# A change to a kernel

A Trainium2 kernel in raw Bass. Each change is traced through the code before it is run; then its result is given, and at the end why.

## The inputs

From the reference program:

~~~python
kernel_name = 'mk_recurrent_d1_jaxref_r8_b58ba0'
_drawn_inputs = setup_inputs
def setup_inputs(seed: int=0):
    np.random.seed(seed)
    _w = jnp.asarray
    def _L0_attn_setup():
        import jax, jax.numpy as jnp
        import numpy as np
        EMBED_DIM = 256
        NUM_HEADS = 32
        HEAD_DIM = EMBED_DIM // NUM_HEADS
        BATCH = 2
        SEQ_LEN = 256
        key = jax.random.key(seed)
        ks = jax.random.split(key, 5)
        scale = 1.0 / np.sqrt(EMBED_DIM)
        x = jax.random.normal(ks[0], (BATCH, SEQ_LEN, EMBED_DIM), dtype=jnp.float32)
        Wq = jax.random.normal(ks[1], (EMBED_DIM, EMBED_DIM), dtype=jnp.float32) * scale
        Wk = jax.random.normal(ks[2], (EMBED_DIM, EMBED_DIM), dtype=jnp.float32) * scale
        Wv = jax.random.normal(ks[3], (EMBED_DIM, EMBED_DIM), dtype=jnp.float32) * scale
        Wo = jax.random.normal(ks[4], (EMBED_DIM, EMBED_DIM), dtype=jnp.float32) * scale
        return {'x': x, 'Wq': Wq, 'Wk': Wk, 'Wv': Wv, 'Wo': Wo}
    _L0_attn_in = _L0_attn_setup()
    def _L0_ffn_setup():
        import jax, jax.numpy as jnp
        import numpy as np
        N_GROUP = 8
        TOPK_GROUP = 3
        TOP_K = 6
        ROUTED_SCALE = 1.0
        key = jax.random.key(seed)
        ks = jax.random.split(key, 8)
        B, S, H, I, E = (2, 256, 256, 128, 32)
        SI = 2 * I
        s = 0.02
        return {'hidden_states': jax.random.normal(ks[0], (B, S, H), jnp.float32), 'gate_weight': jax.random.normal(ks[1], (E, H), jnp.float32) * s, 'w1': jax.random.normal(ks[2], (E, I, H), jnp.float32) * s, 'w2': jax.random.normal(ks[3], (E, H, I), jnp.float32) * s, 'w3': jax.random.normal(ks[4], (E, I, H), jnp.float32) * s, 'sw1': jax.random.normal(ks[5], (SI, H), jnp.float32) * s, 'sw2': jax.random.normal(ks[6], (H, SI), jnp.float32) * s, 'sw3': jax.random.normal(ks[7], (SI, H), jnp.float32) * s}
    _L0_ffn_in = _L0_ffn_setup()
    _d = {'L0_attn_x': _L0_attn_in['x'], 'L0_attn_Wq': _L0_attn_in['Wq'], 'L0_attn_Wk': _L0_attn_in['Wk'], 'L0_attn_Wv': _L0_attn_in['Wv'], 'L0_attn_Wo': _L0_attn_in['Wo'], 'L0_ffn_gate_weight': _L0_ffn_in['gate_weight'], 'L0_ffn_w1': _L0_ffn_in['w1'], 'L0_ffn_w2': _L0_ffn_in['w2'], 'L0_ffn_w3': _L0_ffn_in['w3'], 'L0_ffn_sw1': _L0_ffn_in['sw1'], 'L0_ffn_sw2': _L0_ffn_in['sw2'], 'L0_ffn_sw3': _L0_ffn_in['sw3']}
    _x0 = _d['L0_attn_x']
    _d['L0_attn_x'] = jax.random.normal(jax.random.fold_in(jax.random.key(seed), 1), (8, 512, 256), dtype=_x0.dtype)
    del _x0
    return _d
def setup_inputs(seed=0):
    import zlib
    import numpy as np
    out = dict(_drawn_inputs(seed))
    spreads = {}
    factors = {'L0_attn_Wq': 7.196,
     'L0_attn_Wk': 7.267,
     'L0_attn_Wv': 7.167,
     'L0_attn_Wo': 7.189,
     'L0_ffn_gate_weight': 8.0,
     'L0_ffn_w1': 8.0,
     'L0_ffn_w2': 8.0,
     'L0_ffn_w3': 8.0,
     'L0_ffn_sw1': 7.606,
     'L0_ffn_sw2': 7.551,
     'L0_ffn_sw3': 7.53}
    for name, (base, spread) in spreads.items():
        noise = np.random.default_rng([zlib.crc32(name.encode()), seed]).standard_normal(out[name].shape)
        drawn = base * np.exp(spread * noise) if base else spread * noise
        out[name] = jnp.asarray(drawn.astype(out[name].dtype))
    for name, factor in factors.items():
        out[name] = (out[name] * factor).astype(out[name].dtype)
    return out
~~~

## The kernel

This version passes the check below. Parts that the changes do not touch are left out, as marked.

~~~python
from contextlib import ExitStack
import numpy as np
import concourse.bass as bass
from concourse import mybir
ALU = mybir.AluOpType
# ... lines 6 to 12 stand in the diff
B, S, H = 8, 512, 256
T = B * S
TILES = T // P
TB = S // P
HC = H // P
E, I, SI = 32, 128, 256
GROUPS, TOP_GROUPS, TOP_K = 8, 3, 6
PER_GROUP = E // GROUPS
HEAD_DIM = 8
SCALE = 1.0 / float(np.sqrt(HEAD_DIM))
EPS = 1e-5
XN_RING = 3
# ... lines 25 to 83 stand in the diff
            return ctx.enter_context(nc.sbuf_tensor(name, shape, dt))
        def sem(name):
            return ctx.enter_context(nc.semaphore(name))
        def sems(name, n):
            return [sem(f"{name}{i}") for i in range(n)]
        slots_d = nc.dram_tensor("slots_d", [SLOTS, H], F32).ap()
        ysh_d = nc.dram_tensor("ysh_d", [T, H], F32).ap()
        table_d = nc.dram_tensor("table_d", [2 * P], I32).ap()
        x_b, ysh_b = (a.rearrange("(b t p) c -> b p t c", t=TB, p=P) for a in (x, ysh_d))
        x_t, ysh_t, out_t = (a.rearrange("(t p) c -> t p c", p=P) for a in (x, ysh_d, out))
        w_all = sb("w_all", [P, E * WEXP])
        s_all = sb("s_all", [P, TILES * H])
        places = {"at": 0}
        early = sb("early", [P, 9632])
# ... lines 98 to 102 left out
            return v.rearrange("p (c n) -> p c n", c=c)
# ... lines 104 to 114 stand in the diff
        tri = sb("tri", [P, P], BF16)
        ones = sb("ones", [P, P], BF16)
        work = sb("work", [P, 9 * 512 + 2 * 1024])
        def part(at, n, c=None):
            return chunks(work[:, at:at + n], c) if c else work[:, at:at + n]
        g_s, a_s, p_s, r_s, m_s = (part(512 * k, 512, HC) for k in range(5))
        silu_s = [part(2560 + 512 * k, 512) for k in range(2)]
        hT_s = part(3584, 1024, HC)
        y_s = [part(4608 + 1024 * k, 1024, TB) for k in range(2)]
# ... lines 124 to 148 stand in the diff
        expd = shifted
        cnt_et, inc_et, pos, wts = gt, eq, pref, scores
        by_rank = carve(BATCH_ROWS * E)
# ... lines 152 to 156 left out
        row1, row2, row3 = (sb(n, [P, TB]) for n in ("row1", "row2", "row3"))
        slot_at = sb("slot_at", [P, GATHERS], I32)
        wk = sb("wk", [P, GATHERS])
        first = sb("first", [P, E])
# ... lines 161 to 168 left out
        at = places["at"] - BATCH_ROWS * E - 5 * gfull - 7 * full
# ... lines 170 to 174 left out
        expert, expert_i = sb("expert", [P, 2]), sb("expert_i", [P, 2], I32)
        table = sb("table", [P, 2], I32)
        stats = sb("stats", [P, TB, 6])
        mv = sb("mv", [P, TB, 2])
        var, std, rough, newt, rstd = (sb(n, [P, TB]) for n in ("var", "std", "rough", "newt", "rstd"))
        ps = ctx.enter_context(nc.psum_tensor("ps", [P, 8, 512], F32))
        s_const = sem("s_const")
# ... lines 182 to 190 stand in the diff
        s_var = sem("s_var")
        s_warm = sem("s_warm")
        s_std = sem("s_std")
# ... lines 194 to 203 stand in the diff
        s_shift = sem("s_shift")
        s_exp = sem("s_exp")
        s_sel = sem("s_sel")
# ... lines 207 to 210 left out
        s_table = sem("s_table")
        s_table_d = sem("s_table_d")
        s_tables = sem("s_tables")
        s_pads = sems("s_pads", B)
        s_disp = sems("s_disp", XN_RING)
# ... lines 216 to 218 left out
        s_silu = sem("s_silu")
        s_h = sem("s_h")
# ... lines 221 to 223 left out
        s_at = sem("s_at")
        s_mx = sem("s_mx")
        s_nmx = sem("s_nmx")
# ... lines 227 to 237 stand in the diff
        def turned_half(v, n):
            return v[:, :, 2 * n * P:(2 * n + 2) * P]
        def turned_psum(n):
# ... lines 241 to 253 stand in the diff
        ENG = mybir.EngineType
        @block.sync
# ... lines 256 to 326 stand in the diff
        def _(pool):
            pool.memset(ident[:], 0.0).then_inc(s_const, 1)
# ... lines 329 to 341 left out
            for b in range(B):
# ... lines 343 to 345 left out
                for t in range(TB):
                    for k in range(TOP_K):
                        at = b * BATCH_ROWS + t * TOP_K + k
                        pool.indirect_dma_start(slots_d[:, :], bass.IndirectOffsetOnAxis(ap=slot_at[:, at:at + 1], axis=0),
                                                xn[b % XN_RING][:, t, :], None, bounds_check=SLOTS - 1,
                                                oob_is_err=False).then_inc(s_disp[b % XN_RING], 16)
            stored = 0
# ... lines 353 to 359 stand in the diff
                    if at >= RING:
                        pool.wait_ge(s_acc, at - RING + 1)
                    pool.indirect_dma_start(gath[:, at % RING, :], None, slots_d[:, :],
                                            bass.IndirectOffsetOnAxis(ap=slot_at[:, at:at + 1], axis=0),
                                            bounds_check=SLOTS - 1, oob_is_err=False).then_inc(s_gath[at % RING], 16)
# ... lines 365 to 372 stand in the diff
            def turned(b):
                for n in range(2):
                    act.wait_ge(s_xt_ps, b * 2 + n + 1)
                    act.activation(turned_half(xnT[b % 2], n), turned_psum(n), ACT.Copy).then_inc(s_xt, 1)
            def gate_scores(b):
                act.wait_ge(s_lg_ps, b + 1)
# ... lines 379 to 421 stand in the diff
                        act.wait_ge(s_ysh[b % 2], 16 * (b // 2))
                    act.wait_ge(s_y_ps, b * 2 + n + 1)
                    act.activation(y_s[b % 2][:, 2 * n:2 * n + 2, :],
                                   ps[:, 6 + n, :].rearrange("p (t c) -> p t c", c=H), ACT.Copy).then_inc(s_y, 1)
# ... lines 426 to 431 left out
                act.activation(m_s, chunks(ps[:, 1, :]), ACT.Copy).then_inc(s_m, 1)
                if not last:
                    gram(b + 1)
                for n in range(2):
                    act.wait_ge(s_at_ps, b * 2 + n + 1)
# ... lines 437 to 488 stand in the diff
            pe.wait_ge(s_gw, 16)
            def turn(b):
                for n in range(2):
                    pe.wait_ge(s_xn, b * TB + 2 * n + 2)
                    if n == 0 and b >= 2:
                        pe.wait_ge(s_at, b * 2 - 2)
                    elif n == 0 and b == 1:
                        pe.wait_ge(s_pos, 1)
                    for t in range(2):
                        for c in range(HC):
                            mm = pe.transpose(ps[:, 2 + n, (c * 2 + t) * P:(c * 2 + t + 1) * P],
                                              xn[b % XN_RING][:, 2 * n + t, c * P:(c + 1) * P], ident[:])
                    mm.then_inc(s_xt_ps, 1)
            def gate(b):
                if b >= 1:
                    pe.wait_ge(s_h, b * HC - 1)
                for t in range(TB):
                    if t % 2 == 0:
                        pe.wait_ge(s_xt, b * 2 + t // 2 + 1)
                    for c in range(HC):
                        mm = pe.matmul(ps[:, 4, t * E:(t + 1) * E], xnT[b % 2][:, c, t * P:(t + 1) * P],
                                       g_w[:, c, :], start=(c == 0), stop=(c == HC - 1))
                mm.then_inc(s_lg_ps, 1)
            def count(b):
                pe.wait_ge(s_sel, b + 1)
                pe.matmul(ps[:, count_bank(b), 0:full], ones[:], sel16[:], start=True, stop=True)
                pe.matmul(ps[:, count_bank(b), full:2 * full], tri[:], sel16[:], start=True, stop=True).then_inc(s_cnt, 1)
            def product(bank, lhs, rhs, done):
                for m in range(HC):
                    for k in range(HC):
# ... lines 519 to 530 stand in the diff
                    for k in range(HC):
                        at = (2 * n + t) * P
                        mm = pe.matmul(ps[:, bank + n, t * H:(t + 1) * H], lhs[:, k, at:at + P], rhs[:, k, :],
                                       start=(k == 0), stop=(k == HC - 1))
                mm.then_inc(done, 1)
            def gram(b, m):
                for t in range(TB):
                    mm = pe.matmul(ps[:, 0, m * H:(m + 1) * H], xn[b % XN_RING][:, t, m * P:(m + 1) * P],
                                   xn[b % XN_RING][:, t, :], start=(t == 0), stop=(t == TB - 1))
                mm.then_inc(s_g_ps, 1)
            def batch(b):
                last = b == B - 1
# ... lines 543 to 550 stand in the diff
                if b >= 1:
                    pe.wait_ge(s_m, b)
# ... lines 553 to 559 stand in the diff
                product(0, w_q, a_s, s_s_ps)
                if not last:
                    gate(b + 1)
                pe.wait_ge(s_h, b * HC + HC)
# ... lines 564 to 569 left out
                if not last:
                    gram(b + 1, 0)
# ... lines 572 to 580 stand in the diff
            turn(0)
            gate(0)
# ... lines 583 to 644 stand in the diff
                for t in range(TB):
# ... lines 646 to 648 left out
                dve.tensor_scalar(var[:], mv[:, :, 1], EPS, None, ALU.add).then_inc(s_var, 1)
# ... lines 650 to 667 left out
            def then(ins):
                links["n"] += 1
                ins.then_inc(s_chain, 1)
                dve.wait_ge(s_chain, links["n"])
# ... lines 672 to 677 left out
            def choose(vals, n, k, above, same, prefix, chosen, again):
# ... lines 679 to 688 left out
                then(dve.tensor_tensor(chosen, above, prefix, ALU.add))
            def route(b):
# ... lines 691 to 700 stand in the diff
                then(dve.tensor_tensor(by(scores, E), by(expd, E), spread(row3[:], E), ALU.mult))
# ... lines 702 to 757 left out
            def weigh(b):
# ... lines 759 to 762 left out
                dve.tensor_tensor(ranked, every_rank(pos), top8[:, :, 0:TOP_K].unsqueeze(3).to_broadcast(
                    [P, TB, TOP_K, E]), ALU.is_equal)
# ... lines 765 to 771 stand in the diff
            def finish_table():
# ... lines 773 to 793 stand in the diff
                dve.wait_ge(s_s_ps, b + 1)
                dve.tensor_reduce(mx[:], chunks(ps[:, 0, :]), AX_X, ALU.max).then_inc(s_mx, 1)
                dve.wait_ge(s_mx, b + 1)
                dve.tensor_scalar(nmx[:], mx[:], -SCALE, None, ALU.mult).then_inc(s_nmx, 1)
                dve.wait_ge(s_ex, b * HC + HC)
                dve.reciprocal(rinv[:], rsum[:]).then_inc(s_ri, 1)
                dve.wait_ge(s_ri, b + 1)
# ... lines 801 to 807 stand in the diff
                if b + 2 < B:
                    normal(b + 2)
# ... lines 810 to 819 stand in the diff
            dve.memset(first[:], 0.0)
            for v in (grown, moved):
# ... lines 822 to 879 stand in the diff
# ... lines 880 to 902 left out
~~~

## The check

Each version is built for the chip and then run in the instruction-level simulator with its race detector on. The run must end, and the outputs must be finite and agree with the reference within bounds. A version can fail by a data race, a semaphore race, a deadlock, NaN or inf, wrong values, a read of memory that it has not written, or a refusal by the build. The simulator fills memory that was never written with NaN and refuses most reads of bytes that still belong to an earlier tile.

## Change 1, to the kernel above

~~~diff
--- before.py
+++ after.py
@@ -6,7 +6,6 @@
 ACT = mybir.ActivationFunctionType
 F32 = mybir.dt.float32
 BF16 = mybir.dt.bfloat16
-F16 = mybir.dt.float16
 I32 = mybir.dt.int32
 AX_X = mybir.AxisListType.X
 P = 128
@@ -25,59 +24,23 @@
 BATCH_ROWS = TB * TOP_K
 WEXP = HC * 2 * I + H
 EB = E // B
-HALF = EB // 2
-X_UP, W_UP = 256.0, 64.0
-PARTS = ((0, 0), (0, 1), (1, 0))
 SLOT_TILES = T * TOP_K // P + E
-PAIRS, UNROLL = SLOT_TILES // 2, 6
-RING = 2 * UNROLL
+PAIRS, DEEP = SLOT_TILES // 2, 6
+RING = 2 * DEEP
+HELD = 12
 GATHERS = TILES * TOP_K
 GATHER_PAIRS = GATHERS // 2
-BEHIND = 4 * UNROLL
+BEHIND = 4 * DEEP
 SLOTS = SLOT_TILES * P
-class Item:
-    def __init__(self, round, c):
-        self.round, self.c = round, c
-        self.static = isinstance(round, int)
-        self.n = round * UNROLL + c
-        self.slot = c % UNROLL
-    def rounds(self, each, back=0):
-        return self.round * each + each * ((self.c - back) // UNROLL)
-    def behind(self, k):
-        return not self.static or self.n >= k
 def registers(nc, engine, table, at, n, most):
     return nc.values_load_multi_w_load_instructions(
         table[0:1, bass.ds(at, n)], engines=[engine], min_val=0, max_val=most,
         skip_runtime_bounds_check_because="the tables' entries are bounded where they are computed")[1]
-def staged(eng, stages, numbers=None):
-    first = min(-lead for _, lead, _ in stages) // UNROLL
-    last = -(-max(n - lead for _, lead, n in stages) // UNROLL)
-    def busy(r):
-        return [[0 <= r * UNROLL + c + lead < n for c in range(UNROLL)] for _, lead, n in stages]
-    def even(r):
-        return r >= 1 and all(all(b) or not any(b) for b in busy(r)) and all(
-            r * UNROLL + lead >= (UNROLL if lead > -BEHIND else 2 * UNROLL) for (_, lead, _), b in zip(stages, busy(r)) if any(b))
-    def one(round, r):
-        loaded = numbers(round, r) if numbers else None
-        for c in range(UNROLL):
-            for k, (stage, lead, _) in enumerate(stages):
-                if busy(r)[k][c]:
-                    item = Item(round, c + lead)
-                    if loaded:
-                        item.number = lambda h, at=c + lead: loaded[2 * at + h]
-                    stage(item)
-    r = first
-    while r < last:
-        same = r
-        while even(r) and same < last and even(same) and busy(same) == busy(r):
-            same += 1
-        if same - r >= 2:
-            with eng.Fori(r, same) as k:
-                one(k, r)
-            r = same
-        else:
-            one(r, r)
-            r += 1
+def in_steps(*stages):
+    for s in range(min(-lead for _, lead, _ in stages), max(n - lead for _, lead, n in stages)):
+        for stage, lead, n in stages:
+            if 0 <= s + lead < n:
+                stage(s + lead)
 def gated_attention_moe(nc, x, wq, wk_, wvT, wo, gwT, wexp, sw13T, sw2T, out):
     with ExitStack() as ctx:
         def sb(name, shape, dt=F32):
@@ -104,11 +67,7 @@
         xn = [chunks(carve(TB * H), TB) for _ in range(XN_RING)]
         xnT = [chunks(carve(HC * S)) for _ in range(2)]
         w_q, w_k, w_vT, w_o, sw2 = (chunks(carve(HC * H)) for _ in range(5))
-        raw_at = (2 * TB * H, 2 * HC * S + XN_RING * TB * H + 5 * HC * H)
-        raw_last = [early[:, at:at + HALF * WEXP].rearrange("p (e c) -> p e c", e=HALF) for at in raw_at]
-        sw13_raw = w_all[:, (E - 2) * WEXP:(E - 2) * WEXP + 2 * HC * SI]
-        sw13 = sb("sw13", [P, 2, 2, HC, SI], F16)
-        xnT16 = sb("xnT16", [P, 2, HC, S], F16)
+        sw13 = sb("sw13", [P, 2, HC, SI])
         g_w = sb("g_w", [P, HC, E])
         pad = sb("pad", [P, H])
         ident = sb("ident", [P, P])
@@ -124,25 +83,20 @@
         mx, nmx, rsum, rinv = (sb(n, [P, HC]) for n in ("mx", "nmx", "rsum", "rinv"))
         slot = part(0, RING * H, RING)
         at = RING * H
-        xT = [part(at + 2 * H * k, 2 * H).bitcast(F16).rearrange("p (s h c n) -> p s h c n", s=2, h=2, c=HC)
-              for k in range(2)]
-        at += 4 * H
+        xT = [part(at + 2 * H * k, 2 * H).rearrange("p (h c n) -> p h c n", h=2, c=HC) for k in range(2)]
         silu_e, h_e = ([part(at + (2 * n + k) * 2 * I, 2 * I, 2) for k in range(2)] for n in range(2))
         at += 8 * I
-        hT_e = [part(at + 2 * P * k, 2 * P).bitcast(F16).rearrange("p (s h n) -> p s h n", s=2, h=2) for k in range(2)]
+        hT_e = [part(at + 2 * P * k, 2 * P, 2) for k in range(2)]
         at += 4 * P
         g_l = [part(at + H * k, H) for k in range(2)]
         assert at + 2 * H <= work.shape[1]
         gath = early[:, 0:RING * H].rearrange("p (k c) -> p k c", k=RING)
-        at = raw_at[0] + HALF * WEXP
-        w_off = early[0:1, at:at + SLOT_TILES].bitcast(I32)
-        assert RING * H <= at and at + SLOT_TILES <= XN_RING * TB * H + HC * S
-        at = XN_RING * TB * H + HC * S
-        y_e = early[:, at:at + RING * H].rearrange("p (k c) -> p k c", k=UNROLL)
+        w_off = sb("w_off", [1, 2 * P], I32)
+        at = RING * H
+        y_e = early[:, at:at + RING * H].rearrange("p (k c) -> p k c", k=DEEP)
         at += RING * H
         x_l, ysh_l, o_l = ([early[:, at + (2 * n + k) * H:at + (2 * n + k + 1) * H] for k in range(2)] for n in range(3))
-        assert at + 6 * H <= places["at"] + HALF * WEXP
-        w16 = w_all[:].bitcast(F16)
+        assert at + 6 * H <= places["at"]
         full, gfull = TB * E, TB * GROUPS
         logits, shifted, scores, masked, gt, eq, pref, sel = (carve(full) for _ in range(8))
         gs, ggt, geq, gpref, gsel = (carve(gfull) for _ in range(5))
@@ -182,9 +136,6 @@
         s_w = sem("s_w")
         s_gw = sem("s_gw")
         s_wexp = sem("s_wexp")
-        s_wlast = sem("s_wlast")
-        s_whi = sem("s_whi")
-        s_wlo = sem("s_wlo")
         s_x = sems("s_x", B)
         s_stats = sem("s_stats")
         s_ln = sem("s_ln")
@@ -194,10 +145,7 @@
         s_xn = sem("s_xn")
         s_xt_ps = sem("s_xt_ps")
         s_xt = sem("s_xt")
-        s_xthi = sem("s_xthi")
-        s_xtlo = sem("s_xtlo")
-        s_sw_raw = sem("s_sw_raw")
-        s_swhi, s_swlo = sem("s_swhi"), sem("s_swlo")
+        s_sw13 = sem("s_sw13")
         s_lg_ps = sem("s_lg_ps")
         s_lg = sem("s_lg")
         s_chain = sem("s_chain")
@@ -227,11 +175,10 @@
         s_ex = sem("s_ex")
         s_ri = sem("s_ri")
         s_ysh = sems("s_ysh", 2)
-        s_slot = sems("s_slot", UNROLL)
+        s_slot = sems("s_slot", DEEP)
         s_eT_ps, s_eab_ps, s_ehT_ps, s_ey_ps = (sem(n) for n in ("s_eT_ps", "s_eab_ps", "s_ehT_ps", "s_ey_ps"))
-        s_eThi, s_eT, s_esilu, s_eh = (sem(n) for n in ("s_eThi", "s_eT", "s_esilu", "s_eh"))
-        s_ehThi, s_ehT, s_ey = (sem(n) for n in ("s_ehThi", "s_ehT", "s_ey"))
-        s_store = sems("s_store", UNROLL)
+        s_eT, s_esilu, s_eh, s_ehT, s_ey = (sem(n) for n in ("s_eT", "s_esilu", "s_eh", "s_ehT", "s_ey"))
+        s_store = sems("s_store", DEEP)
         s_gath = sems("s_gath", RING)
         s_xl, s_yshl, s_out = (sems(n, 2) for n in ("s_xl", "s_yshl", "s_out"))
         s_acc, s_gate, s_sg, s_o = (sem(n) for n in ("s_acc", "s_gate", "s_sg", "s_o"))
@@ -241,13 +188,8 @@
             return chunks(ps[:, 2 + n, :])
         def count_bank(b):
             return 2 if b == 0 else 5
-        def weights_of(b, low):
-            return w16[:, b * (EB * 2 * WEXP):(b + 1) * (EB * 2 * WEXP)].rearrange(
-                "p (e c) -> p e c", e=EB)[:, :, low * WEXP:(low + 1) * WEXP]
-        def raw_weights(b):
-            return w_all[:, (b + 1) * (EB * WEXP):(b + 2) * (EB * WEXP)].rearrange("p (e c) -> p e c", e=EB)
         def up(p):
-            return ps[:, 2 + p.slot % 2, :].rearrange("p (h w n) -> p h w n", h=2, w=2)
+            return ps[:, 2 + p % 2, :].rearrange("p (h w n) -> p h w n", h=2, w=2)
         def rows_of(b):
             return s_all[:, b * TB * H:(b + 1) * TB * H]
         block = ctx.enter_context(nc.Block())
@@ -256,71 +198,60 @@
         def _(sp):
             def load_x(b):
                 sp.dma_start(rows_of(b).rearrange("p (t c) -> p t c", c=H), x_b[b]).then_inc(s_x[b], 16)
-            def load_rest():
-                for dst, src in ((w_k, wk_), (w_q, wq), (sw2, sw2T), (w_o, wo), (w_vT, wvT)):
-                    sp.dma_start(dst, src.rearrange("(c p) n -> p c n", p=P)).then_inc(s_w, 16)
-                for b in range(2, B):
-                    load_x(b)
             for b in range(2):
                 load_x(b)
+            for dst, src in ((w_k, wk_), (w_q, wq), (sw2, sw2T), (w_o, wo), (w_vT, wvT)):
+                sp.dma_start(dst, src.rearrange("(c p) n -> p c n", p=P)).then_inc(s_w, 16)
             sp.wait_ge(s_const, 2)
             at = 0
             for b in range(B):
                 to = (b + 1) * BATCH_ROWS + E
+                if b >= 2:
+                    sp.wait_ge(s_sel, b - 1)
+                    load_x(b)
                 sp.dma_start(slots_d[at * P:to * P].rearrange("(n p) c -> p n c", p=P),
                              pad[:].unsqueeze(1).to_broadcast([P, to - at, H])).then_inc(s_pads[b], 16)
                 at = to
-                if b == 0:
-                    load_rest()
             sp.wait_ge(s_table, 1)
-            sp.wait_ge(s_disp[2], 16 * BATCH_ROWS * 2)
-            sp.wait_ge(s_at, 2 * (B - 1))
-            for k in range(2):
-                at = ((B - 1) * EB + k * HALF) * WEXP
-                sp.dma_start(raw_last[k], wexp[:, at:at + HALF * WEXP].rearrange("p (e c) -> p e c", e=HALF)).then_inc(
-                    s_wlast, 16)
             with nc.allow_non_contiguous_dma(reason="a small table"):
                 sp.dma_start(table_d.rearrange("(c p) -> p c", p=P), table[:]).then_inc(s_table_d, 16)
             sp.wait_ge(s_table_d, 16)
-            sp.dma_start(w_off, table_d[0:SLOT_TILES].unsqueeze(0)).then_inc(s_tables, 16)
-            sp.wait_ge(s_tables, 16)
+            sp.dma_start(w_off[:], table_d.unsqueeze(0)).then_inc(s_tables, 16)
             for k, n in enumerate((3, 3, 2)):
                 sp.wait_ge(s_disp[k], 16 * BATCH_ROWS * n)
             sp.wait_ge(s_at, 2 * B)
             for k in range(2):
                 sp.wait_ge(s_ysh[k], 16 * (B // 2))
-            sp.wait_ge(s_wlo, B + 1)
             def rows_of_pair(p):
-                return slots_d[bass.ds(p.n * (2 * P), 2 * P), :].rearrange("(h p) c -> p h c", p=P)
+                return slots_d[p * (2 * P):(p + 1) * (2 * P), :].rearrange("(h p) c -> p h c", p=P)
             def load_slots(p):
-                if p.behind(UNROLL):
-                    sp.wait_ge(s_eT_ps, p.n - UNROLL + 1)
-                sp.dma_start(slot[:, 2 * p.slot:2 * p.slot + 2, :], rows_of_pair(p)).then_inc(s_slot[p.slot], 16)
+                k = p % DEEP
+                if p >= DEEP:
+                    sp.wait_ge(s_eT_ps, p - DEEP + 1)
+                sp.dma_start(slot[:, 2 * k:2 * k + 2, :], rows_of_pair(p)).then_inc(s_slot[k], 16)
             def store_y(p):
-                sp.wait_ge(s_ey, p.n + 1)
-                sp.dma_start(rows_of_pair(p), y_e[:, p.slot, :].rearrange("p (h c) -> p h c", h=2)).then_inc(
-                    s_store[p.slot], 16)
-            def token_tile(q):
-                return q.round * 2 + (q.c // 3), (q.c // 3) % 2
+                sp.wait_ge(s_ey, p + 1)
+                sp.dma_start(rows_of_pair(p), y_e[:, p % DEEP, :].rearrange("p (h c) -> p h c", h=2)).then_inc(
+                    s_store[p % DEEP], 16)
             def load_shared(q):
-                if q.slot % 3 == 2:
-                    t, k = token_tile(q)
-                    if q.behind(2 * 3):
+                if q % 3 == 2:
+                    t = q // 3
+                    if t >= 2:
                         sp.wait_ge(s_acc, t * TOP_K - 2 * TOP_K + 1)
-                    sp.dma_start(ysh_l[k], ysh_t[t] if q.static else ysh_d[bass.ds(t * P, P), :]).then_inc(s_yshl[k], 16)
+                    sp.dma_start(ysh_l[t % 2], ysh_t[t]).then_inc(s_yshl[t % 2], 16)
             def load_x_again(q):
-                if q.slot % 3 == 0:
-                    t, k = token_tile(q)
-                    if q.behind(2 * 3):
+                if q % 3 == 0:
+                    t = q // 3
+                    if t >= 2:
                         sp.wait_ge(s_o, t - 1)
-                    sp.dma_start(x_l[k], x_t[t] if q.static else x[bass.ds(t * P, P), :]).then_inc(s_xl[k], 16)
+                    sp.dma_start(x_l[t % 2], x_t[t]).then_inc(s_xl[t % 2], 16)
             def store_out(q):
-                if q.slot % 3 == 0:
-                    t, k = token_tile(q)
+                if q % 3 == 0:
+                    t = q // 3
                     sp.wait_ge(s_o, t + 1)
-                    sp.dma_start(out_t[t] if q.static else out[bass.ds(t * P, P), :], o_l[k]).then_inc(s_out[k], 16)
-            staged(sp, [(store_y, -2, PAIRS), (load_slots, UNROLL, PAIRS), (load_shared, -BEHIND + UNROLL, GATHER_PAIRS),
-                        (load_x_again, -BEHIND, GATHER_PAIRS), (store_out, -BEHIND - UNROLL, GATHER_PAIRS)])
+                    sp.dma_start(out_t[t], o_l[t % 2]).then_inc(s_out[t % 2], 16)
+            in_steps((store_y, -2, PAIRS), (load_slots, DEEP, PAIRS), (load_shared, -BEHIND + DEEP, GATHER_PAIRS),
+                     (load_x_again, -BEHIND, GATHER_PAIRS), (store_out, -BEHIND - DEEP, GATHER_PAIRS))
             for k in range(2):
                 sp.wait_ge(s_out[k], 16 * (TILES // 2))
         @block.gpsimd
@@ -353,7 +284,7 @@
             for t in range(TILES):
                 complete = min(-(-((t + 1) * TOP_K + E - 1) // 2), PAIRS)
                 for pair in range(stored, complete):
-                    pool.wait_ge(s_store[pair % UNROLL], 16 * (pair // UNROLL + 1))
+                    pool.wait_ge(s_store[pair % DEEP], 16 * (pair // DEEP + 1))
                 stored = complete
                 for k in range(TOP_K):
                     at = t * TOP_K + k
@@ -365,8 +296,7 @@
         @block.scalar
         def _(act):
             act.dma_start(g_w[:], gwT.rearrange("(c p) n -> p c n", p=P)).then_inc(s_gw, 16)
-            act.dma_start(sw13_raw.rearrange("p (w c n) -> p w c n", w=2, c=HC),
-                          sw13T.rearrange("w (c p) n -> p w c n", p=P)).then_inc(s_sw_raw, 16)
+            act.dma_start(sw13[:], sw13T.rearrange("w (c p) n -> p w c n", p=P)).then_inc(s_sw13, 16)
             def root(b):
                 act.wait_ge(s_var, b + 1)
                 act.activation(std[:], var[:], ACT.Sqrt).then_inc(s_std, 1)
@@ -379,43 +309,27 @@
                 if b >= 1:
                     act.wait_ge(s_shift, b)
                 act.activation(logits, ps[:, 4, 0:full], ACT.Copy).then_inc(s_lg, 1)
-                for n in range(2):
-                    act.activation(turned_half(xnT16[:, 0], n), turned_psum(n), ACT.Copy, scale=X_UP).then_inc(s_xthi, 1)
                 act.wait_ge(s_shift, b + 1)
                 act.activation(expd, shifted, ACT.Exp).then_inc(s_exp, 1)
-            def high_weights(b):
-                act.wait_ge(s_wexp, b * 16 + 16)
-                if b >= 1:
-                    act.wait_ge(s_wlo, b)
-                act.activation(weights_of(b, 0), raw_weights(b), ACT.Copy, scale=W_UP).then_inc(s_whi, 1)
-            def high_weights_last():
-                act.wait_ge(s_wlast, 32)
-                act.wait_ge(s_wlo, B - 1)
-                for k in range(2):
-                    act.activation(weights_of(B - 1, 0)[:, k * HALF:(k + 1) * HALF], raw_last[k], ACT.Copy,
-                                   scale=W_UP).then_inc(s_whi, 1)
             def gram(b):
                 act.wait_ge(s_g_ps, b * HC + HC)
                 act.activation(g_s, chunks(ps[:, 0, :]), ACT.Copy).then_inc(s_g, 1)
             def batch(b):
                 last = b == B - 1
-                if not last:
-                    act.dma_start(w_all[:, (b + 1) * (EB * WEXP):(b + 2) * (EB * WEXP)],
-                                  wexp[:, b * (EB * WEXP):(b + 1) * (EB * WEXP)]).then_inc(s_wexp, 16)
+                act.dma_start(w_all[:, b * (EB * WEXP):(b + 1) * (EB * WEXP)],
+                              wexp[:, b * (EB * WEXP):(b + 1) * (EB * WEXP)]).then_inc(s_wexp, 16)
                 act.wait_ge(s_a_ps, b + 1)
                 act.activation(a_s, chunks(ps[:, 1, :]), ACT.Copy).then_inc(s_a, 1)
                 for m in range(HC):
                     act.wait_ge(s_ab_ps, b * HC + m + 1)
-                    act.activation(silu_s[m], ps[:, 4 + 2 * m, :], ACT.Silu, scale=1.0 / (X_UP * W_UP)).then_inc(s_silu, 1)
+                    act.activation(silu_s[m], ps[:, 4 + 2 * m, :], ACT.Silu).then_inc(s_silu, 1)
                 if not last:
                     turned(b + 1)
                 act.wait_ge(s_nmx, b + 1)
                 for c in range(HC):
                     act.activation(p_s[:, c, :], ps[:, 0, c * H:(c + 1) * H], ACT.Exp, bias=nmx[:, c:c + 1],
                                    scale=SCALE, accum_out=rsum[:, c:c + 1]).then_inc(s_ex, 1)
-                if last:
-                    high_weights_last()
-                else:
+                if not last:
                     gate_scores(b + 1)
                 for n in range(2):
                     if n == 0 and b >= 2:
@@ -437,52 +351,39 @@
                     act.activation(rows_of(b)[:, n * 2 * H:(n + 1) * 2 * H], ps[:, 2 + n, :], ACT.Copy).then_inc(s_at, 1)
                 if b + 2 < B:
                     root(b + 2)
-                if not last:
-                    high_weights(b)
             act.wait_ge(s_const, 2)
             act.activation(std[:, 0:1], pad[:, 0:1], ACT.Sqrt).then_inc(s_warm, 1)
             act.wait_ge(s_warm, 1)
             root(0)
-            act.wait_ge(s_sw_raw, 16)
-            act.activation(sw13[:, 0].rearrange("p w c n -> p (w c n)"), sw13_raw, ACT.Copy, scale=W_UP).then_inc(s_swhi, 1)
             turned(0)
             root(1)
             gate_scores(0)
             gram(0)
             for b in range(B):
                 batch(b)
-            def high_rows(p):
-                if p.behind(2):
-                    act.wait_ge(s_eab_ps, p.n - 1)
-                act.wait_ge(s_eT_ps, p.n + 1)
-                act.activation(xT[p.slot % 2][:, 0].rearrange("p h c n -> p (h c n)"), ps[:, 0, :], ACT.Copy,
-                               scale=X_UP).then_inc(s_eThi, 1)
+            def turned_rows(p):
+                if p >= 2:
+                    act.wait_ge(s_eab_ps, p - 1)
+                act.wait_ge(s_eT_ps, p + 1)
+                act.activation(xT[p % 2].rearrange("p h c n -> p (h c n)"), ps[:, 0, :], ACT.Copy).then_inc(s_eT, 1)
             def silu(p):
-                if p.behind(2):
-                    act.wait_ge(s_eh, p.n - 1)
-                act.wait_ge(s_eab_ps, p.n + 1)
-                act.activation(silu_e[p.slot % 2], up(p)[:, :, 0, :], ACT.Silu,
-                               scale=1.0 / (X_UP * W_UP)).then_inc(s_esilu, 1)
+                if p >= 2:
+                    act.wait_ge(s_eh, p - 1)
+                act.wait_ge(s_eab_ps, p + 1)
+                act.activation(silu_e[p % 2], up(p)[:, :, 0, :], ACT.Silu).then_inc(s_esilu, 1)
             def gate(q):
-                if q.slot % 3 == 2:
-                    t = q.round * 2 + q.c // 3
-                    if q.behind(2 * 3):
+                if q % 3 == 2:
+                    t = q // 3
+                    if t >= 2:
                         act.wait_ge(s_o, t - 1)
                     act.wait_ge(s_acc, t * TOP_K + TOP_K)
-                    act.activation(g_l[(q.c // 3) % 2], ps[:, 1, 0:H], ACT.Silu).then_inc(s_gate, 1)
-            def turned_hidden(p):
-                if p.behind(2):
-                    act.wait_ge(s_ey_ps, p.n - 1)
-                act.wait_ge(s_ehT_ps, p.n + 1)
-                act.activation(hT_e[p.slot % 2][:, 0].rearrange("p h n -> p (h n)"), ps[:, 4 + p.slot % 2, 0:2 * P],
-                               ACT.Copy).then_inc(s_ehThi, 1)
+                    act.activation(g_l[t % 2], ps[:, 1, 0:H], ACT.Silu).then_inc(s_gate, 1)
             def evict(p):
-                if p.behind(UNROLL):
-                    act.wait_ge(s_store[p.slot], p.rounds(16))
-                act.wait_ge(s_ey_ps, p.n + 1)
-                act.activation(y_e[:, p.slot, :], ps[:, 6 + p.slot % 2, :], ACT.Copy).then_inc(s_ey, 1)
-            staged(act, [(high_rows, 2, PAIRS), (silu, 1, PAIRS), (gate, -BEHIND, GATHER_PAIRS), (turned_hidden, 0, PAIRS),
-                         (evict, -1, PAIRS)])
+                if p >= DEEP:
+                    act.wait_ge(s_store[p % DEEP], p // DEEP * 16)
+                act.wait_ge(s_ey_ps, p + 1)
+                act.activation(y_e[:, p % DEEP, :], ps[:, 6 + p % 2, :], ACT.Copy).then_inc(s_ey, 1)
+            in_steps((turned_rows, 2, PAIRS), (silu, 1, PAIRS), (gate, -BEHIND, GATHER_PAIRS), (evict, -1, PAIRS))
         @block.tensor
         def _(pe):
             pe.wait_ge(s_const, 13)
@@ -519,12 +420,11 @@
                         mm = pe.matmul(ps[:, bank, m * H:(m + 1) * H], lhs[:, k, m * P:(m + 1) * P], rhs[:, k, :],
                                        start=(k == 0), stop=(k == HC - 1))
                 mm.then_inc(done, 1)
-            def shared_up(m):
+            def shared_up(b, m):
                 for w in range(2):
-                    for n, (w_low, x_low) in enumerate(PARTS):
-                        for k in range(HC):
-                            mm = pe.matmul(ps[:, 4 + 2 * m + w, :], sw13[:, w_low, w, k, m * P:(m + 1) * P],
-                                           xnT16[:, x_low, k, :], start=(n == 0 and k == 0), stop=(n == 2 and k == HC - 1))
+                    for k in range(HC):
+                        mm = pe.matmul(ps[:, 4 + 2 * m + w, :], sw13[:, w, k, m * P:(m + 1) * P],
+                                       xnT[b % 2][:, k, :], start=(k == 0), stop=(k == HC - 1))
                 mm.then_inc(s_ab_ps, 1)
             def half_by_tile(n, bank, lhs, rhs, done):
                 for t in range(2):
@@ -543,8 +443,8 @@
                 pe.wait_ge(s_lg, b + 1)
                 if b >= 1:
                     pe.wait_ge(s_pos, b + 1)
-                pe.wait_ge(s_xtlo, b * 2 + 2)
-                shared_up(0)
+                pe.wait_ge(s_xt, b * 2 + 2)
+                shared_up(b, 0)
                 if b == 0:
                     count(b)
                 pe.wait_ge(s_g, b + 1)
@@ -553,7 +453,7 @@
                 product(1, g_s, w_k, s_a_ps)
                 if b >= 1:
                     pe.wait_ge(s_y, b * 2)
-                shared_up(1)
+                shared_up(b, 1)
                 if not last:
                     turn(b + 1)
                 pe.wait_ge(s_a, b + 1)
@@ -572,9 +472,7 @@
                     gram(b + 1, 1)
                     count(b + 1)
                 pe.wait_ge(s_m, b + 1)
-                if not last:
-                    pe.wait_ge(s_xtlo, b * 2 + 4)
-                else:
+                if last:
                     pe.wait_ge(s_at, b * 2)
                 for n in range(2):
                     half_by_tile(n, 2, xnT[b % 2], m_s, s_at_ps)
@@ -583,62 +481,60 @@
             for m in range(HC):
                 gram(0, m)
             pe.wait_ge(s_w, 16 * 5)
-            pe.wait_ge(s_swlo, 1)
+            pe.wait_ge(s_sw13, 16)
             for b in range(B):
                 batch(b)
             pe.wait_ge(s_tables, 16)
-            pe.wait_ge(s_wlo, B + 1)
+            pe.wait_ge(s_wexp, 16 * B)
             pe.wait_ge(s_at, 2 * B)
             pe.wait_ge(s_y, 2 * B)
+            at_weights = {}
+            def hold(p):
+                if p % HELD == 0:
+                    lo, hi = 2 * max(p - 3, 0), 2 * min(p + HELD, PAIRS)
+                    at_weights.update(zip(range(lo, hi), registers(nc, ENG.PE, w_off, lo, hi - lo, (E - 1) * WEXP)))
             def turn_rows(p):
-                if p.behind(1):
-                    pe.wait_ge(s_eT, p.n)
-                pe.wait_ge(s_slot[p.slot], p.rounds(16) + 16)
+                if p >= 1:
+                    pe.wait_ge(s_eT, p)
+                pe.wait_ge(s_slot[p % DEEP], p // DEEP * 16 + 16)
                 for h in range(2):
                     for c in range(HC):
                         mm = pe.transpose(ps[:, 0, (h * HC + c) * P:(h * HC + c + 1) * P],
-                                          slot[:, 2 * p.slot + h, c * P:(c + 1) * P], ident[:])
+                                          slot[:, 2 * (p % DEEP) + h, c * P:(c + 1) * P], ident[:])
                 mm.then_inc(s_eT_ps, 1)
             def hidden(p):
-                pe.wait_ge(s_eT, p.n + 1)
-                if p.behind(2):
-                    pe.wait_ge(s_eh, p.n - 1)
+                hold(p)
+                pe.wait_ge(s_eT, p + 1)
+                if p >= 2:
+                    pe.wait_ge(s_eh, p - 1)
                 for h in range(2):
-                    for n, (x_low, w_low) in enumerate(PARTS):
-                        for k in range(HC):
-                            mm = pe.matmul(ps[:, 2 + p.slot % 2, h * 2 * I:(h + 1) * 2 * I], xT[p.slot % 2][:, x_low, h, k, :],
-                                           w16[:, bass.ds(p.number(h) + w_low * WEXP + k * 2 * I, 2 * I)],
-                                           start=(n == 0 and k == 0), stop=(n == 2 and k == HC - 1))
+                    for k in range(HC):
+                        mm = pe.matmul(ps[:, 2 + p % 2, h * 2 * I:(h + 1) * 2 * I], xT[p % 2][:, h, k, :],
+                                       w_all[:, bass.ds(at_weights[2 * p + h] + k * 2 * I, 2 * I)],
+                                       start=(k == 0), stop=(k == HC - 1))
                 mm.then_inc(s_eab_ps, 1)
             def turn_hidden(p):
-                pe.wait_ge(s_eh, p.n + 1)
-                if p.behind(2):
-                    pe.wait_ge(s_ehT, p.n - 1)
+                pe.wait_ge(s_eh, p + 1)
+                if p >= 2:
+                    pe.wait_ge(s_ehT, p - 1)
                 for h in range(2):
-                    mm = pe.transpose(ps[:, 4 + p.slot % 2, h * P:(h + 1) * P], h_e[p.slot % 2][:, h, :], ident[:])
+                    mm = pe.transpose(ps[:, 4 + p % 2, h * P:(h + 1) * P], h_e[p % 2][:, h, :], ident[:])
                 mm.then_inc(s_ehT_ps, 1)
             def expert_out(p):
-                pe.wait_ge(s_ehT, p.n + 1)
-                if p.behind(2):
-                    pe.wait_ge(s_ey, p.n - 1)
+                pe.wait_ge(s_ehT, p + 1)
+                if p >= 2:
+                    pe.wait_ge(s_ey, p - 1)
                 for h in range(2):
-                    for n, (h_low, w_low) in enumerate(PARTS):
-                        mm = pe.matmul(ps[:, 6 + p.slot % 2, h * H:(h + 1) * H], hT_e[p.slot % 2][:, h_low, h, :],
-                                       w16[:, bass.ds(p.number(h) + w_low * WEXP + HC * 2 * I, H)],
-                                       start=(n == 0), stop=(n == 2))
+                    mm = pe.matmul(ps[:, 6 + p % 2, h * H:(h + 1) * H], hT_e[p % 2][:, h, :],
+                                   w_all[:, bass.ds(at_weights[2 * p + h] + HC * 2 * I, H)], start=True, stop=True)
                 mm.then_inc(s_ey_ps, 1)
-            def offsets(round, r):
-                lo, hi = (min(max(UNROLL * r + e, 0), PAIRS) for e in (-1, UNROLL + 2))
-                if lo >= hi:
-                    return {}
-                at = registers(nc, ENG.PE, w_off, round * RING + 2 * (lo - UNROLL * r), 2 * (hi - lo), (E - 1) * 2 * WEXP)
-                return {2 * (lo - UNROLL * r) + k: v for k, v in enumerate(at)}
-            staged(pe, [(turn_hidden, 0, PAIRS), (expert_out, -1, PAIRS), (turn_rows, 3, PAIRS), (hidden, 2, PAIRS)], offsets)
+            in_steps((turn_hidden, 0, PAIRS), (expert_out, -1, PAIRS), (turn_rows, 3, PAIRS), (hidden, 2, PAIRS))
         @block.vector
         def _(dve):
             LN_STEPS = 8
             def normal(b):
                 base = b * LN_STEPS
+                dve.wait_ge(s_x[b], 16)
                 for t in range(TB):
                     dve.bn_stats(stats[:, t, :], rows_of(b)[:, t * H:(t + 1) * H]).then_inc(s_stats, 1)
                 dve.wait_ge(s_stats, b * TB + TB)
@@ -691,10 +587,6 @@
                 dve.wait_ge(s_lg, b + 1)
                 then(dve.tensor_reduce(row1[:], by(logits, E), AX_X, ALU.max))
                 dve.tensor_tensor(by(shifted, E), by(logits, E), spread(row1[:], E), ALU.subtract).then_inc(s_shift, 1)
-                for n in range(2):
-                    dve.wait_ge(s_xthi, b * 2 + n + 1)
-                    dve.scalar_tensor_tensor(turned_half(xnT16[:, 1], n), turned_psum(n), X_UP, turned_half(xnT16[:, 0], n),
-                                             ALU.mult, ALU.subtract).then_inc(s_xtlo, 1)
                 dve.wait_ge(s_exp, b + 1)
                 then(dve.tensor_reduce(row2[:], by(expd, E), AX_X, ALU.add))
                 then(dve.reciprocal(row3[:], row2[:]))
@@ -765,7 +657,7 @@
                 then(dve.tensor_tensor(wts, masked, sel, ALU.mult))
                 dve.tensor_reduce(row1[:], by(wts, E), AX_X, ALU.add)
                 then(dve.tensor_tensor(ranked, ranked, every_rank(wts), ALU.mult))
-                then(dve.tensor_scalar(row2[:], row1[:], 1e-20, W_UP, ALU.add, ALU.mult))
+                then(dve.tensor_scalar(row2[:], row1[:], 1e-20, None, ALU.add))
                 dve.reciprocal(row3[:], row2[:])
                 then(dve.tensor_reduce(to, by(by_rank, E), AX_X, ALU.add))
                 then(dve.tensor_tensor(by(to, TOP_K), by(to, TOP_K), spread(row3[:], TOP_K), ALU.mult))
@@ -773,21 +665,10 @@
                 then(dve.tensor_copy(expert_i[:], expert[:]))
                 then(dve.tensor_scalar(expert_i[:], expert_i[:], E - 1, None, ALU.bitwise_and))
                 then(dve.tensor_copy(expert[:], expert_i[:]))
-                dve.tensor_scalar(table[:], expert[:], float(2 * WEXP), None, ALU.mult).then_inc(s_table, 1)
+                dve.tensor_scalar(table[:], expert[:], float(WEXP), None, ALU.mult).then_inc(s_table, 1)
             def hidden(b, m):
                 dve.wait_ge(s_silu, b * HC + m + 1)
-                dve.scalar_tensor_tensor(hT_s[:, m, :], ps[:, 5 + 2 * m, :], 1.0 / (X_UP * W_UP), silu_s[m],
-                                         ALU.mult, ALU.mult).then_inc(s_h, 1)
-            def low_weights(b):
-                dve.wait_ge(s_whi, b + 1)
-                dve.scalar_tensor_tensor(weights_of(b, 1), raw_weights(b), W_UP, weights_of(b, 0),
-                                         ALU.mult, ALU.subtract).then_inc(s_wlo, 1)
-            def low_weights_last():
-                for k in range(2):
-                    dve.wait_ge(s_whi, B + k)
-                    dve.scalar_tensor_tensor(weights_of(B - 1, 1)[:, k * HALF:(k + 1) * HALF], raw_last[k], W_UP,
-                                             weights_of(B - 1, 0)[:, k * HALF:(k + 1) * HALF],
-                                             ALU.mult, ALU.subtract).then_inc(s_wlo, 1)
+                dve.tensor_tensor(hT_s[:, m, :], ps[:, 5 + 2 * m, :], silu_s[m], ALU.mult).then_inc(s_h, 1)
             def batch(b):
                 hidden(b, 0)
                 hidden(b, 1)
@@ -801,7 +682,6 @@
                 for c in range(HC):
                     dve.tensor_scalar(p_s[:, c, :], p_s[:, c, :], rinv[:, c:c + 1], None, ALU.mult).then_inc(s_p, 1)
                 if b == B - 1:
-                    low_weights_last()
                     return
                 route(b + 1)
                 place(b + 1)
@@ -810,10 +690,7 @@
                 weigh(b + 1)
                 if b + 2 == B:
                     finish_table()
-                low_weights(b)
-            dve.wait_ge(s_x[0], 16)
             normal(0)
-            dve.wait_ge(s_x[1], 16)
             normal(1)
             dve.wait_ge(s_const, 13)
             dve.tensor_copy(tile_row[:], tile_i[:])
@@ -822,58 +699,46 @@
                 dve.memset(v[:, :, 0:1], 0.0)
             dve.memset(steps[:, 0:1], 0.0)
             then(dve.memset(expert[:], 0.0))
-            dve.wait_ge(s_swhi, 1)
-            dve.scalar_tensor_tensor(sw13[:, 1].rearrange("p w c n -> p (w c n)"), sw13_raw, W_UP,
-                                     sw13[:, 0].rearrange("p w c n -> p (w c n)"), ALU.mult, ALU.subtract).then_inc(s_swlo, 1)
             route(0)
             place(0)
             weigh(0)
-            for c in range(2, B):
-                dve.wait_ge(s_x[c], 16)
             for b in range(B):
                 batch(b)
             def sums(q):
-                t = q.round * 2 + q.c // 3
-                if q.slot % 3 == 0:
-                    if q.behind(3):
+                t, k = q // 3, q // 3 % 2
+                if q % 3 == 0:
+                    if t >= 1:
                         dve.wait_ge(s_gate, t)
-                    dve.wait_ge(s_yshl[(q.c // 3) % 2], q.round * 16 + 16 * (q.c // 6) + 16)
-                for h in range(2):
-                    k = 2 * q.slot + h
-                    at = 2 * q.n + h
-                    so_far = ysh_l[(q.c // 3) % 2] if q.slot % 3 == 0 and h == 0 else ps[:, 1, 0:H]
-                    if q.behind(1) or h:
+                    dve.wait_ge(s_yshl[k], 16 * (t // 2) + 16)
+                for at in (2 * q, 2 * q + 1):
+                    if at >= 1:
                         dve.wait_ge(s_acc, at)
-                    dve.wait_ge(s_gath[k], q.rounds(16) + 16)
-                    dve.scalar_tensor_tensor(ps[:, 1, 0:H], gath[:, k, :], wk[:, bass.ds(at, 1)], so_far,
-                                             ALU.mult, ALU.add).then_inc(s_acc, 1)
-                if q.slot % 3 == 1 and q.behind(3):
-                    finish(t - 1, (q.c // 3 - 1) % 2, q.round * 16 + 16 * ((q.c - 3) // 6), q.behind(9))
-            def finish(t, k, before, reused):
+                    dve.wait_ge(s_gath[at % RING], 16 * (at // RING) + 16)
+                    dve.scalar_tensor_tensor(ps[:, 1, 0:H], gath[:, at % RING, :], wk[:, at:at + 1],
+                                             ysh_l[k] if at % TOP_K == 0 else ps[:, 1, 0:H], ALU.mult, ALU.add).then_inc(s_acc, 1)
+                if q % 3 == 1 and t >= 1:
+                    finish(t - 1)
+            def finish(t):
+                k = t % 2
                 dve.wait_ge(s_gate, t + 1)
-                dve.tensor_tensor(g_l[k], g_l[k], s_all[:, bass.ds(t * H, H)], ALU.mult).then_inc(s_sg, 1)
+                dve.tensor_tensor(g_l[k], g_l[k], s_all[:, t * H:(t + 1) * H], ALU.mult).then_inc(s_sg, 1)
                 dve.wait_ge(s_sg, t + 1)
-                dve.wait_ge(s_xl[k], before + 16)
-                if reused:
-                    dve.wait_ge(s_out[k], before)
+                dve.wait_ge(s_xl[k], 16 * (t // 2) + 16)
+                if t >= 2:
+                    dve.wait_ge(s_out[k], 16 * (t // 2))
                 dve.tensor_tensor(o_l[k], g_l[k], x_l[k], ALU.add).then_inc(s_o, 1)
-            def low_rows(p):
-                dve.wait_ge(s_eThi, p.n + 1)
-                dve.scalar_tensor_tensor(xT[p.slot % 2][:, 1].rearrange("p h c n -> p (h c n)"), ps[:, 0, :], X_UP,
-                                         xT[p.slot % 2][:, 0].rearrange("p h c n -> p (h c n)"),
-                                         ALU.mult, ALU.subtract).then_inc(s_eT, 1)
             def hidden_rows(p):
-                dve.wait_ge(s_esilu, p.n + 1)
-                if p.behind(2):
-                    dve.wait_ge(s_ehT_ps, p.n - 1)
-                dve.scalar_tensor_tensor(h_e[p.slot % 2], up(p)[:, :, 1, :], 1.0 / (X_UP * W_UP),
-                                         silu_e[p.slot % 2], ALU.mult, ALU.mult).then_inc(s_eh, 1)
-            def low_hidden(p):
-                dve.wait_ge(s_ehThi, p.n + 1)
-                dve.tensor_tensor(hT_e[p.slot % 2][:, 1].rearrange("p h n -> p (h n)"), ps[:, 4 + p.slot % 2, 0:2 * P],
-                                  hT_e[p.slot % 2][:, 0].rearrange("p h n -> p (h n)"), ALU.subtract).then_inc(s_ehT, 1)
-            staged(dve, [(sums, -BEHIND, GATHER_PAIRS), (low_rows, 2, PAIRS), (hidden_rows, 1, PAIRS), (low_hidden, 0, PAIRS)])
-            finish(TILES - 1, (TILES - 1) % 2, 16 * ((TILES - 1) // 2), True)
+                dve.wait_ge(s_esilu, p + 1)
+                if p >= 2:
+                    dve.wait_ge(s_ehT_ps, p - 1)
+                dve.tensor_tensor(h_e[p % 2], up(p)[:, :, 1, :], silu_e[p % 2], ALU.mult).then_inc(s_eh, 1)
+            def turned_hidden(p):
+                dve.wait_ge(s_ehT_ps, p + 1)
+                if p >= 2:
+                    dve.wait_ge(s_ey_ps, p - 1)
+                dve.tensor_copy(hT_e[p % 2].rearrange("p h n -> p (h n)"), ps[:, 4 + p % 2, 0:2 * P]).then_inc(s_ehT, 1)
+            in_steps((sums, -BEHIND, GATHER_PAIRS), (hidden_rows, 1, PAIRS), (turned_hidden, 0, PAIRS))
+            finish(TILES - 1)
 def kernel(L0_attn_x, L0_attn_Wq, L0_attn_Wk, L0_attn_Wv, L0_attn_Wo, L0_ffn_gate_weight, L0_ffn_w1, L0_ffn_w2,
            L0_ffn_w3, L0_ffn_sw1, L0_ffn_sw2, L0_ffn_sw3):
     import concourse.bacc as bacc
~~~

### Trace

1. The hunks, in order.
- Constants: F16, HALF, X_UP, W_UP and PARTS go. UNROLL becomes DEEP = 6, RING stays 12 and HELD = 12 is new. `Item`/`staged` (with `Fori`) become `in_steps`, fully unrolled.
- Buffers: `sw13` becomes fp32 [P,2,2,256]. `xnT16`, `raw_last`, `sw13_raw` and `w16` go. `xT` and `hT_e` become fp32. `w_off` is its own [1,256] I32 tensor, and `y_e`, `x_l`, `ysh_l`, `o_l` move within `early`.
- Semaphores: s_wlast, s_whi, s_wlo, s_xthi, s_xtlo, s_sw*, s_eThi and s_ehThi go; s_sw13 is added.
- SP: x loads for b >= 2 wait on s_sel, the table load changes, and integer stages replace items.
- Pool: a rename. ACT: `wexp` goes to region b for all 8 batches, splits go, scales go, `turned_rows` fills `xT`.
- PE: `shared_up` reads `xnT`; waits change; `hold` loads registers; single fp32 matmuls.
- DVE: `normal` waits for its own x; splits go; the W_UP and WEXP factors change; `turned_hidden` moves here.

2. Space. `sw13` was 2048 fp16 = 4096 B and is now 1024 fp32 = 4096 B. `xnT16` (4096 B) goes and `w_off` adds 1024 B. The total falls.
In `early`: xn is 3072 columns, xnT 2048 and five weights 2560, so `places["at"]` = 7680. `gath` ends at 3072, `y_e` at 6144, and the last six rows of H at 7680. The assert `at + 6 * H <= places["at"]` holds with equality.
In `work`: slot ends at 3072, xT at 4096, silu_e/h_e at 5120, hT_e at 5632, g_l at 6144, below 6656.

3. Do the new overlays meet live readers? `y_e` covers xnT, w_q and w_k. `evict(0)` waits for s_ey_ps, which follows every batch matmul on PE, and the Trainium skill's TensorE page says matmuls complete in program order. `x_l`, `ysh_l` and `o_l` cover w_vT, w_o and sw2. Their loads follow SP's `wait_ge(s_at, 2 * B)`, after the last PE product. `slot`, over g_s to silu_s, follows the same wait. The parts over y_s are filled only after s_slot, which SP posts after its s_ysh waits. `gath` over xn is filled after s_store. All closed.

4. Expert weights. Old batches wrote raw data one region ahead. Now batch b writes columns b*3072 to (b+1)*3072 for b = 0..7, the last ending at 24576 = E*WEXP. Eight increments give 128, and PE waits `s_wexp, 16 * B`, the full total. The shared semaphore is never read at a partial value in the printed lines. The table is expert*768, the top entry is 23808, and the last read ends at 23808+512+256 = 24576. In bounds.

5. Scales. `silu` and `hidden` lose 1/(X_UP*W_UP) together with the inputs' factors. The expert output loses W_UP, and `row2` loses its factor W_UP in the routing denominator. The result is unchanged in scale, and fp32 products are no less precise than the splits.

6. Shared experts. `shared_up(b, 0)` reads `xnT[b % 2]` after `wait_ge(s_xt, b * 2 + 2)`, and sw13 after `s_sw13, 16`. Could ACT overwrite xnT under a reader? `turned(b+1)` writes the other half, last read by batch b-1. It waits for transposes that PE issues after those reads. Closed.

7. PSUM banks 2 and 3 lost the s_xtlo wait before `half_by_tile`. Batch 0: turn(1) fills both, and ACT is now the only reader. `gate(1)` waits s_xt up to 1*2+1+1 = 4, and it precedes the product in bank 2. Middle batch 3: gate(4) waits for s_xt 10, the full count. Last batch: no turn(b+1), and `s_at, 14` covers batch 6's eviction. count(0) in bank 2 follows s_xt 2, and turn(1) waits `s_pos, 1`. Bank 5: `s_pos, b + 1` still stands before shared_up(b, 0). Bank 4: `s_lg, b + 1` stands. Closed.

8. x loads. load_x(2) waits s_sel >= 1, posted in route(0) before batch(0). normal(2) runs inside batch(0) and waits `s_x[2], 16`. load_x(7) waits s_sel >= 6, batch 5's selection, made in DVE batch(4); normal(7) is in batch(5). pads[7] follows it, and is needed only for dispatch 7. No cycle. Both initial calls now wait inside `normal`.

9. Removed DVE work in `route`: shifted is written with s_shift, ACT waits and writes expd, and DVE waits s_exp. The split instructions between fed nothing else. The weigh line keeps its `then`.

10. Pipeline order at step s. PE: turn_hidden(s), expert_out(s-1), turn_rows(s+3), hidden(s+2). ACT: turned_rows(s+2), silu(s+1), gate(s-24), evict(s-1). DVE: sums(s-24), hidden_rows(s+1), turned_hidden(s).
Start: PE turn_rows(0) at -3; ACT turned_rows(0) at -2 gives s_eT 1; PE turn_rows(1) and hidden(0) at -2 proceed. ACT turned_rows(2) at 0 needs s_eab_ps 1, given at -2.
General: hidden(s+2) needs s_eT s+3 (ACT, step s) and s_eh s+1 (DVE, step s-1). That ACT step needs turn_rows(s+2) from PE step s-1. expert_out(s-1) needs turned_hidden(s-1), step s-1, which needs turn_hidden(s-1). No edge goes forward. Last: hidden(111) at step 109, expert_out(111) at 112, evict(111) at 112.

11. Reuse in the expert phase. Bank 0: turn_rows(p) waits s_eT p, ACT's read of p-1. Banks 2/3: hidden waits s_eh p-1, and DVE there follows s_esilu, so both readers are done. Banks 4/5: s_ehT p-1. Banks 6/7: s_ey p-1. xT: s_eab_ps p-1. h_e: s_ehT_ps p-1. hT_e: `dve.wait_ge(s_ey_ps, p - 1)`. ACT silu and DVE hidden_rows of one bank are serialised by s_esilu. Each DVE operation has at most one PSUM input.

12. Combine stage. Tile t's gathers need pairs up to 3t+18. SP stores the last at step 3t+20, and DVE sums for q = 3t run at step 3t+24. load_shared(t) at 3t+20 waits for sums at step 3t+18. load_x_again(t) at 3t+24 waits for finish(t-2) at 3t+22. store_out(t) at 3t+30 follows finish(t) at 3t+28. The final finish(31) waits s_gate 32 from gate(95), s_xl[1] = 256, and s_out[1] = 240 from t = 29. Each semaphore has one DMA in flight between waits. Closed.

13. Registers. hold(0) loads entries 0..23, hold(12) entries 18..47 (30 values), and hold(108) 210..223. expert_out(9) runs before hold(12) in its step; the next is expert_out(10), entries 20 and 21, present. `w_off` has 256 entries written after s_table_d, and PE waits `s_tables, 16`. Thirty live values against 18 before: the Trainium skill does not say how many registers there are. This stays as a small build risk.

14. Weighing: no ordering or value fault was found. The riskiest new access is the product into banks 2 and 3 without s_xtlo, closed by gate's `pe.wait_ge(s_xt, b * 2 + t // 2 + 1)`. Register pressure is the residual doubt. The forecast is a pass.

Verdict before the run: it passes the check (chance of passing: 90 in 100).

### Result

The version failed with a data race.

~~~text
RaceCondition: Single-core race (core 0)
WRITE(work) without proper synchronization with prior op READ(work) which is PE instruction #545, but this WRITE is only synchronized with PE instructions through #540.
Prior Instruction I-4382 :  PE Matmult out=[dt.float32@ps_set+1536:[[4096, 128], [1, 256]]] in=[dt.float32@w_all_set:R[PE_tmp_4380][[24576, 128], [1, 256]], dt.float32@work_set+3584:[[6656, 128], [1, 128]]] start_tensor_calc=True stop_tensor_calc=False tile_size=(128, 128) tile_position=(0, 0) 
Current Instruction I-11977 : DVE TensorTensor wait:S[s_esilu]>=1 out=[dt.float32@work_set+3584:[[6656, 128], [1, 256]]] in=[dt.float32@ps_set+1152:[[4096, 128], [256, 2], [1, 128]], dt.float32@work_set+3072:[[6656, 128], [1, 256]]] op=AluOpType.mult  update:S[s_eh]++1
~~~

## Trying a fix

The DVE write is `h_e[0]` at work column 3584, in `hidden_rows(0)`. PE instruction #545 reads 128 columns at 3584 for bank 3 (ps+1536): `xT[1]`, in `hidden(1)`. The waited s_esilu of 1 covers pair 0's matmuls only, through #540. Change 1 deleted `at += 4 * H` after `xT`. So `xT` occupies 3072 to 4096, and `silu_e` starts at 3072 as well, `h_e` at 3584; the message's second input, work+3072, is `silu_e[0]`. Step 2's layout counted an advance that the code no longer has. A repair must restore the 2 * 2 * H = 1024 columns. A wait would leave `silu_e[0]` on `xT[0]` and stall the pipeline. The later advances, `8 * I` and `4 * P`, and those in `early` are still present.

~~~diff
--- before.py
+++ after.py
@@ -85,4 +85,5 @@
         at = RING * H
         xT = [part(at + 2 * H * k, 2 * H).rearrange("p (h c n) -> p h c n", h=2, c=HC) for k in range(2)]
+        at += 4 * H
         silu_e, h_e = ([part(at + (2 * n + k) * 2 * I, 2 * I, 2) for k in range(2)] for n in range(2))
         at += 8 * I
~~~

With the advance restored, `silu_e` starts at 4096, `h_e` at 4608, `hT_e` at 5120 and `g_l` at 5632, ending at 6144 of 6656 columns, so the assert holds. These are the offsets before the change. The parts now over `y_s` are filled behind `s_slot`, which follows the s_ysh waits. The remaining risk is a later fault in the expert or combine phase that this early race hid; the printed waits there appear complete. Chance of passing: 92 in 100.

The patched version passed the check.

The run bears out the cause: with the columns disjoint, no race is left, and no later fault was hidden behind it. The patch cures the fault, adds no wait and gives up no part of the change. That a wait would "stall the pipeline" was neither run nor timed; `hidden(1)` does not wait for `hidden_rows(0)`. No other place to mend shows in the printed lines. The patched version was not run on a chip.

## Why change 1 failed

The rule that decides, from the message and the code, is that a write must be ordered after every earlier read of its bytes, and between engines that takes a wait. Before the change the advance after `xT` kept its bytes apart from `silu_e` and `h_e`, so no wait between their users was needed.

A chip can be harmed: the engines run in parallel and synchronize only through semaphores, and these views share real bytes. `turned_rows(2)` can likewise overwrite `silu_e[0]` before `hidden_rows(0)` reads it.

The trace in hindsight. Step 2 went wrong. It wrote "xT at 4096, silu_e/h_e at 5120, hT_e at 5632, g_l at 6144", which are the ends with the advance kept. Replaying `at` over the new lines gives a start of 4096 for `hT_e` and 4608 for `g_l`, which ends at 5120, not 6144. Step 1 also listed nothing about the removed advance.

Step 11 then closed each buffer against its own readers only: "xT: s_eab_ps p-1. h_e: s_ehT_ps p-1". It took the buffers as disjoint, which rested on step 2. `hidden_rows(0)` has no wait on `s_eab_ps` 2, so with the right columns the race shows at once. Step 14 named banks 2 and 3 as the riskiest place and found no ordering fault, which is false for the same reason. The register doubt in step 13 stopped neither the build of the failing version nor that of the patched version.

To carry over. When a change rewrites hand-carved views of one buffer, recompute every view's start and end from the new lines alone, including each deleted advance of the running offset. Check ordering across every overlapping pair, since a bound on the last column cannot reveal an overlap.
